# A change to a kernel

A Trainium2 kernel in raw Bass for eight cores. Each change is traced through the code before it is run; then its result is given, and at the end why.

## The inputs

From the reference program:

~~~python
kernel_name = 'mk_seq_preln_d1_jaxref_1024_ed2715'
def setup_inputs(seed: int = 0):
    np.random.seed(seed)
    _w = jnp.asarray
    def _L0_attn_setup():
        import jax, jax.numpy as jnp
        import numpy as np
        B, S, E, H = (2, 2048, 1024, 16)
        D = E // H
        key = jax.random.key(seed)
        ks = jax.random.split(key, 8)
        hidden_states = jax.random.normal(ks[0], (B, S, E), dtype=jnp.float32)
        Wq = jax.random.normal(ks[1], (E, E), dtype=jnp.float32) * 0.02
        Wk = jax.random.normal(ks[2], (E, E), dtype=jnp.float32) * 0.02
        Wv = jax.random.normal(ks[3], (E, E), dtype=jnp.float32) * 0.02
        bq = jnp.zeros((E,), jnp.float32)
        bk = jnp.zeros((E,), jnp.float32)
        bv = jnp.zeros((E,), jnp.float32)
        eye = jnp.eye(E, dtype=jnp.float32)
        Wfq = eye + jax.random.normal(ks[4], (E, E), dtype=jnp.float32) * 0.02
        Wfk = eye + jax.random.normal(ks[5], (E, E), dtype=jnp.float32) * 0.02
        bfq = jnp.zeros((E,), jnp.float32)
        bfk = jnp.zeros((E,), jnp.float32)
        return dict(hidden_states=hidden_states, Wq=Wq, bq=bq, Wk=Wk, bk=bk, Wv=Wv, bv=bv, Wfq=Wfq, bfq=bfq, Wfk=Wfk, bfk=bfk)
    _L0_attn_in = _L0_attn_setup()
    def _L0_ffn_setup():
        import jax, jax.numpy as jnp
        import numpy as np
        HIDDEN = 1024
        INNER = 4096
        def _weight_quant(w):
            scale = 1.0 / jnp.clip(jnp.mean(jnp.abs(w)), 1e-05)
            wq = jnp.clip(jnp.round(w * scale), -1.0, 1.0) / scale
            return w + jax.lax.stop_gradient(wq - w)
        def _act_quant(x):
            scale = 127.0 / jnp.clip(jnp.max(jnp.abs(x), axis=-1, keepdims=True), 1e-05)
            xq = jnp.clip(jnp.round(x * scale), -128.0, 127.0) / scale
            return x + jax.lax.stop_gradient(xq - x)
        def _bitlinear(x, w):
            return jnp.einsum('bsi,oi->bso', _act_quant(x), _weight_quant(w))
        key = jax.random.key(seed)
        k0, k1, k2, k3 = jax.random.split(key, 4)
        x = jax.random.normal(k0, (4, 2048, HIDDEN), dtype=jnp.float32)
        w_gate = jax.random.normal(k1, (INNER, HIDDEN), dtype=jnp.float32) / np.sqrt(HIDDEN)
        w_up = jax.random.normal(k2, (INNER, HIDDEN), dtype=jnp.float32) / np.sqrt(HIDDEN)
        w_down = jax.random.normal(k3, (HIDDEN, INNER), dtype=jnp.float32) / np.sqrt(INNER)
        return {'x': x, 'w_gate': w_gate, 'w_up': w_up, 'w_down': w_down}
    _L0_ffn_in = _L0_ffn_setup()
    _d = {
        "L0_attn_hidden_states": _L0_attn_in["hidden_states"],
        "L0_attn_Wq": _L0_attn_in["Wq"],
        "L0_attn_bq": _L0_attn_in["bq"],
        "L0_attn_Wk": _L0_attn_in["Wk"],
        "L0_attn_bk": _L0_attn_in["bk"],
        "L0_attn_Wv": _L0_attn_in["Wv"],
        "L0_attn_bv": _L0_attn_in["bv"],
        "L0_attn_Wfq": _L0_attn_in["Wfq"],
        "L0_attn_bfq": _L0_attn_in["bfq"],
        "L0_attn_Wfk": _L0_attn_in["Wfk"],
        "L0_attn_bfk": _L0_attn_in["bfk"],
        "L0_ffn_w_gate": _L0_ffn_in["w_gate"],
        "L0_ffn_w_up": _L0_ffn_in["w_up"],
        "L0_ffn_w_down": _L0_ffn_in["w_down"],
    }
    _x0 = _d["L0_attn_hidden_states"]
    _d["L0_attn_hidden_states"] = jax.random.normal(jax.random.fold_in(jax.random.key(seed), 1), (4, 4096, 1024), dtype=_x0.dtype)
    del _x0
    return _d
~~~

## The kernel

This version passes the check below. Parts that the changes do not touch are left out, as marked.

~~~python
import numpy as np
import ml_dtypes
import concourse.bass as bass
import concourse.mybir as mybir
from concourse.bass_utils import run_bass_kernel_spmd
from contextlib import ExitStack
F32 = mybir.dt.float32
F16 = mybir.dt.float16
BF16 = mybir.dt.bfloat16
I32 = mybir.dt.int32
F8 = mybir.dt.float8e4
AX = mybir.AxisListType.X
ALU = mybir.AluOpType
ACTF = mybir.ActivationFunctionType
bfd = ml_dtypes.bfloat16
D = 1024
CH = D // 128
DI = 4096
NPAIR = 8
PSTR = 130
EPS = 1e-5
TQ = 16
TKV = 32
NQ = TQ * 128
ROUND32 = 12582912.0
ROUND16 = 1536.0
DEFER = 5
NE = 8
NWST = 4
NWF = 3
NP1 = 10
NTAIL = 4
NRET = 3
NPRE = 3
LAG = 3
NXF = 6
class Queue:
    def __init__(self, e, sems):
        self.e, self.sems, self.met, self.held, self.n = e, sems, {}, None, 0
    def wait_ge(self, name, value):
        if value <= self.met.get(name, 0):
            return
        self.met[name] = value
        if self.held:
            self.e.wait_ge(*self.held)
        self.held = (self.sems[name], value)
    def put(self, inst, done=None, by=1):
        if self.held:
            inst.wait_op(self.held[0], self.held[1], "sem-ge")
            self.held = None
        if done:
            inst.then_inc(self.sems[done], by)
        return inst
    def tick(self, inst, own):
        self.put(inst, own)
        self.n += 1
        return self.n
    def after(self, own, n):
        self.wait_ge(own, n)
SEMS = """
ids b8 bfk bfq bv dX0 dX1 dX2 dX3 dF4 dF5
dS0 dS1 dS2 dS3 dS4 dS5 dS6 dS7 dW0 dW1 dW2 dW3
dR013 dR014 dR015 dR113 dR114 dR115 dE0 dE1 dE2 dE3 dE4 dL0 dL1
dH0 dH1 dG00 dG01 dG02 dG10 dG11 dG12 dY0 dY1 dY2 dY3 dY4 dY5
XT V CK BK K KV Q CQ MN ctx AT G U down
dve memset mv XH XTe VRv CKv castv TK MK TQ MQ rz CQe BKe brep msum mean scale
deq kvsv rden cm x2 mv2 xc r2 mxr f2 sgu aqT h hmx hs hc y
act r r2a VRa CKa casta EK VE VC EQ unit kvsa aq16 silu hq
xb usc hr
""".split()
def build_nc():
    nc = bass.Bass("TRN2", target_bir_lowering=False,
                   dynamic_dma_scratch_size=1024)
    def ext(name, shape, dt=F32):
        return nc.dram_tensor(name, shape, dt, kind="ExternalInput")
# ... lines 76 to 82 left out
    y_out = nc.dram_tensor("y", [NQ, D], F32, kind="ExternalOutput")
    s_eq = nc.dram_tensor("s_eq", [TQ * D, 128], BF16, kind="Internal")
    s_hq = nc.dram_tensor("s_hq", [TQ * DI, 128], BF16, kind="Internal")
    top = [1152]
    def region(size):
        top[0] += size
        assert top[0] <= 229344, top[0]
        return top[0] - size
    def sb(name, n, dt, off):
        return nc.alloc_sbuf_tensor_at(name, [128, n], dt, offset=off)
    rSM = region(4352)
    rWG, rWU, rWC = region(32768), region(32768), region(32768)
    rWV, rXR, rLG = region(16384), region(16384), region(8192)
    rXT, rXH, rVS = region(16384), region(6144), region(4160)
    rBB, rKV, rTM = region(8192), region(2112), region(4096)
    rBV, rEL, rWS = region(4096), region(2048), region(8192 * NWST)
    rHQ = region(4096)
    rJK = rSM + 2304
    identb = sb("identb", 128, BF16, rSM)
    identh = sb("identh", 128, F16, rSM + 256)
    ones = sb("ones", 128, F32, rSM + 512)
    b8 = sb("b8", 2 * CH, F32, rSM + 1024)
    cst = sb("cst", 8, F32, rSM + 1088)
    absc = sb("absc", 48, F32, rSM + 1152)
    msum = sb("msum", 16, F32, rSM + 1344)
    bnst = sb("bnst", 4 * 12, F32, rSM + 1408)
    mv = sb("mv", 4 * 2, F32, rSM + 1600)
    rr = sb("rr", 4, F32, rSM + 1632)
    nm = sb("nm", 8, F32, rSM + 1664)
    zk = sb("zk", 2, F32, rSM + 1696)
    rz = sb("rz", 2, F32, rSM + 1728)
    ks = sb("ks", 8, F32, rSM + 1760)
    rden = sb("rden", 16, F32, rSM + 1792)
    bn2 = sb("bn2", 12, F32, rSM + 1856)
    mv2 = sb("mv2", 2, F32, rSM + 1920)
    l2 = sb("l2", 16, F32, rSM + 1952)
    hmx = sb("hmx", 8, F32, rSM + 2016)
    hsc = sb("hsc", 32, F32, rSM + 2176)
    nw = sb("nw", 2, F32, rSM + 2112)
    lnv = sb("lnv", 4, F32, rSM + 2144)
    wnat = sb("wnat", CH * D, BF16, rWG)
    wfT = sb("wfT", CH * D, BF16, rWG + 16384)
    wg8 = sb("wg8", CH * DI, F8, rWG)
    stage = sb("stage", 8 * D, F32, rWU)
# ... lines 127 to 131 left out
    vra = sb("vra", 4 * D, F32, rWC)
    vrb = [sb(f"vrb{k}", D, F32, o) for k, o in enumerate(
        [rLG + 4096, rBV, rTM, rBB + 4096])]
    hmid = sb("hmid", DI, F32, rWV)
    xr = sb("xr", 4 * D, F32, rXR)
    lg = sb("lg", 2 * D, F32, rLG)
    hqs = sb("hqs", DI, BF16, rLG)
    xTs = [sb(f"xT{k}", D, BF16, o) for k, o in enumerate(
        [rXT, rXT + 2048, rXT + 4096, rXT + 6144, rXT + 8192, rXT + 10240,
         rHQ, rHQ + 2048])]
    eqs = [sb(f"eq{k}", D, BF16, o) for k, o in enumerate(
        [rHQ, rXT + 10240, rXT + 12288, rXT + 14336, rHQ + 2048])]
    NEQ = len(eqs)
    brep = sb("brep", 2 * CH * 128, BF16, rXT + 12288)
    silu = sb("silu", 2 * 512, F32, rXT + 8192)
    hqTa = sb("hqTa", DI, BF16, rXT)
    hqTb = sb("hqTb", DI, BF16, rBB)
    hqTc = sb("hqTc", 2 * D, BF16, rXT + 12288)
    hqTd = sb("hqTd", 2 * D, BF16, rHQ)
    xhs = [sb("xh", D, BF16, rXH), sb("xh_odd", D, BF16, rXH + 2048)]
    ek = sb("ek", 2 * D, BF16, rXH + 2048)
    aqT = sb("aqT", 2 * D, BF16, rXH)
    aq16 = sb("aq16", D, F16, rXH + 4096)
    vst = sb("vst", 2 * NPAIR * PSTR, BF16, rVS)
    eld = [sb("eld0", D, BF16, rEL), sb("eld1", D, BF16, rVS)]
    bkc = sb("bkc", D, F32, rBB)
# ... lines 158 to 165 left out
    def hqT_at(t, c):
        if t % 3 < 2:
            b = (hqTa, hqTb)[t % 3]
        else:
            b, c = (hqTc, hqTd)[c // 16], c % 16
        return b, c * 128
    def xf(t, a=0, b=D):
        s = t % NXF
        r = xr if s < 4 else xr2
        s = s % 4
        return r[:, s * D + a:s * D + b]
    def xh_of(i):
        return xhs[i % 2 if i < NE else 0]
    def xT_of(i):
        return xTs[i if i < NE else (i - NE) % 5]
    def vraw(i):
        return vra[:, i * D:(i + 1) * D] if i < 4 else vrb[i - 4][...]
    st = ExitStack()
    ps = st.enter_context(nc.psum_tensor("ps", [128, 4096], F32))
    S = {n: st.enter_context(nc.semaphore(n)) for n in SEMS}
    AB = [ps[:, 0:1024], ps[:, 1024:2048]]
    G = [ps[:, 0:512], ps[:, 512:1024]]
    U = [ps[:, 1024:1536], ps[:, 1536:2048]]
    T = ps[:, 2048:2560]
    Tb, Th = T.bitcast(BF16), T.bitcast(F16)
    KB = [ps[:, 2560:3072], ps[:, 3072:3584], ps[:, 3584:4096]]
    def bank4(i):
        return ps[:, 1024 * i:1024 * i + 512].bitcast(BF16)
    wnat3 = wnat[...].rearrange("p (j d) -> p j d", d=D)
    def rows(name, j, dst):
        return (name, j, w_in[name].ap()[j * 128:(j + 1) * 128, :],
                lambda s: s, dst[:, j * D:(j + 1) * D])
    def block(b, h):
        return ("wk", 2 * b + h,
                w_in["wk"].ap()[h * 512:(h + 1) * 512,
                                b * 256:(b + 1) * 256]
                .rearrange("(j p) c -> p j c", p=128),
                lambda s: s.rearrange("p (j c) -> p j c", c=256),
                wnat3[:, 4 * h:4 * h + 4, b * 256:(b + 1) * 256])
# ... lines 205 to 209 left out
    NC = len(pieces)
    NV = 24
    piece_no = {(c[0], c[1]): n for n, c in enumerate(pieces)}
    EARLY = (NV, NV + 1, NV + 2, NV + 4)
    def slot_of(n):
        return stage[:, (n % 8) * D:(n % 8 + 1) * D]
    def on_dve(n):
        return n >= 8 and (n % 2 == 0 if n < NV else n % 4 != 3)
# ... lines 218 to 221 left out
    def cast_of(name, j):
        return cast_at[piece_no[name, j]]
    WI = [wg_in, wu_in, wd_in]
    def unit_src(w, u):
        if w < 2:
            c, h = u // 2, u % 2
            return WI[w].ap()[c * 128:(c + 1) * 128, h * 2048:(h + 1) * 2048]
        return wd_in.ap()[u * 256:(u + 1) * 256, :].rearrange(
            "(c p) i -> p c i", p=128)
    def unit_dst(w, u):
        return (wg8, wu8, wd8)[w][:, u * 2048:(u + 1) * 2048]
# ... lines 233 to 240 left out
    NA = len(units)
    units += [(1, 2, u) for u in range(NP1, 16)] + [(2, 2, u) for u in range(16)]
    unit_no = {k: n for n, k in enumerate(units)}
    NU = len(units)
# ... lines 245 to 247 left out
    slot_len = [4 + (4 if i >= NE else 0) +
                (4 if i in cq_slot or TQ <= i < TKV - DEFER else 0)
                for i in range(TKV - 2)]
    slot_units = {i: [] for i in range(TKV)}
    for n in range(NPRE, NA):
        want = sum(slot_len[:4]) + (n + 1 - NPRE) * sum(slot_len[4:]) / (
            NA - NPRE)
        slot_units[next(i for i in range(TKV - 2) if sum(
            slot_len[:i + 1]) >= want - 1e-6)].append(n)
    slot_of_unit = {n: i for i, l in slot_units.items() for n in l}
    mean_at = {slot_of_unit[unit_no[1, w, 15]] + 2: w for w in range(2)}
    ffn_units = {}
    n1 = NA
    n1 += NTAIL
    for t, at_oc in enumerate([(1, 2, 5, 6, 7), (2, 3, 4, 5, 6, 7), (2, 3, 4, 5, 6, 7), (2,)]):
        ffn_units[t] = {oc: n1 + k for k, oc in enumerate(at_oc)}
        n1 += len(at_oc)
    assert n1 == NU
    wslot_of, k = [], 0
    for n, (p_, w, u) in enumerate(units):
        if w < 2 and u in kept:
            wslot_of.append(None)
        else:
# ... lines 271 to 287 left out
    def wslot(n):
        s = wslot_of[n]
        if s is None:
            k = units[n][2] - 16 + NRET
            return keep[units[n][1]][:, k * 2048:(k + 1) * 2048]
        return wst[:, s * 2048:(s + 1) * 2048]
    def start_unit(q, n):
        p_, w, u = units[n]
        dst = wslot(n)
        if w == 2:
            dst = dst.rearrange("p (c i) -> p c i", i=D)
        if wslot_of[n] is None:
            if w == 0:
                q.wait_ge("CQ", 9)
            else:
                q.wait_ge(*cast_at[NC - 1])
                q.wait_ge(*cast_at[NC - 2])
        elif prev_in_slot[n] is not None:
            q.wait_ge("unit", prev_in_slot[n] + 1)
        q.put(q.e.dma_start(dst, unit_src(w, u)), loaded[n][0], 16)
# ... lines 308 to 321 left out
    seq.append(("Q", late_q[2]))
    bank_of = {k: n % 2 for n, k in enumerate(seq)}
    bank_of["Q", late_q[3]], bank_of["Q", late_q[4]] = 0, 1
    def raw_done(i):
        return ("VRv", 1) if i == 2 else ("VRa", i + 1 if i < 2 else i)
    def cke_done(m):
        return ("CKv" if m % 2 == 0 else "CKa", m // 2 + 1)
    def x_done(i):
        return f"dX{i % 4}", 16 * (i // 4 + 1)
    def x2in_done(t):
        s = t % NXF
        return ((f"dX{s}", 16 * (8 + t // NXF + 1)) if s < 4 else
                (f"dF{s}", 16 * (t // NXF + 1)))
    def y_done(t):
        return f"dY{t % NXF}", 16 * (t // NXF + 1)
    def eqs_done(t):
        return f"dE{t % NEQ}", 16 * (t // NEQ + 1)
    def eld_done(t):
        return f"dL{t % 2}", 16 * (t // 2 + 1)
    def ctx_bank(t, part):
        return KB[part] if t <= LAG + 1 else (KB[0], T, KB[0])[part]
    lg1 = lg[:, D:2 * D]
    lq_at = {t: lg1 for t in range(TQ - DEFER + 1)}
    lq_at[late_q[1]] = lg[:, 0:D]
    lq_at[late_q[2]] = hmid[:, 2 * D:3 * D]
    lq_at[late_q[3]] = lg1
    lq_at[late_q[4]] = hmid[:, 3 * D:4 * D]
    def xsrc(i):
        t, src = (i, x_oth) if i < TQ else (i - TQ, x_own)
        return src.ap()[t * 128:(t + 1) * 128, :]
    def tensor(e):
# ... lines 353 to 355 left out
        def product(key, lhs, rhs, freed):
            b = bank_of[key]
            pe.wait_ge(*free[b])
            free[b] = freed
            for h in range(2):
                for c in range(CH):
                    pe.put(e.matmul(AB[b][:, 512 * h:512 * h + 512], lhs(c),
                                    rhs[:, c * D + 512 * h:c * D + 512 * h + 512],
                                    start=(c == 0), stop=(c == CH - 1)),
                           key[0] if h == 1 and c == CH - 1 else None)
        def x_lhs(i):
            x = xT_of(i)
            return lambda c: x[:, c * 128:c * 128 + 128]
        def col_lhs(m):
            return lambda c: wnat[:, c * D + m * 128:c * D + m * 128 + 128]
        def brep_lhs(k):
            return lambda c: brep[:, k * D + c * 128:k * D + c * 128 + 128]
        def transposes(i, out):
            pe.wait_ge("XH", i + 1)
            pe.wait_ge("ids", 32)
            for c in range(CH):
                pe.put(e.transpose(out[:, c * 128:(c + 1) * 128],
                                   xh_of(i)[:, c * 128:(c + 1) * 128], identb[...]),
                       "XT" if c == CH - 1 else None)
        def v4(i, j):
            pe.wait_ge("XTe", i + 1)
            pe.wait_ge(*cast_of("wvT", j))
            for h in range(2):
                pe.put(e.matmul(
                    ps[:, 1024 * i + 512 * h:1024 * i + 512 * h + 512],
                    xT_of(i)[:, j * 128:j * 128 + 128],
                    wv[:, j * D + 512 * h:j * D + 512 * h + 512],
                    start=(j == 0), stop=(j == CH - 1)),
                    "V" if h == 1 and j == CH - 1 else None)
        def xt(i):
            pe.wait_ge(*t_free[0])
            transposes(i, Tb)
            t_free[0] = ("XTe", i + 1)
# ... lines 394 to 406 left out
        def k_(i):
            pe.wait_ge("XTe", i + 1)
            pe.wait_ge(*cke_done(7))
            pe.wait_ge(*cke_done(6))
            product(("K", i), x_lhs(i), wck, ("TK", i + 1))
        def v_(i):
            pe.wait_ge("XTe", i + 1)
            product(("V", i), x_lhs(i), wv,
                    raw_done(i) if i < NE else ("VC", i + 1))
        def q_(t):
            pe.wait_ge("CQe", 8)
            product(("Q", t), x_lhs(TQ + t), wcq, ("TQ", t + 1))
        def mean(w):
            pe.wait_ge("msum", order_of_scale[w])
            pe.wait_ge(*t_free[0])
            pe.put(e.matmul(T[:, 0:1], ones[...], msum[:, w:w + 1], start=True,
                            stop=True), "MN")
            t_free[0] = ("mean", order_of_scale[w])
# ... lines 425 to 485 left out
        q_(late_q[1])
        def ctx(t, part, bank):
            prs = range(3 * part, min(3 * part + 3, NPAIR))
            pe.wait_ge("kvsv", 1)
            pe.wait_ge("kvsa", 1)
            pe.wait_ge(*eld_done(t))
            for k, pr in enumerate(prs):
                pe.put(e.matmul(
                    bank[:, PSTR * k:PSTR * k + PSTR],
                    eld[t % 2][:, pr * 128:pr * 128 + 128],
                    kvs[:, pr * PSTR:pr * PSTR + PSTR],
                    start=(k == 0), stop=(pr in (2, 5, 7))),
                    "ctx" if pr in (2, 5, 7) else None)
        def aq_transposes(t):
            pe.wait_ge(*t_free[0])
            pe.wait_ge("aq16", t + 1)
            for c in range(CH):
                pe.put(e.transpose(Th[:, c * 128:(c + 1) * 128],
                                   aq16[:, c * 128:(c + 1) * 128], identh[...]),
                       "AT" if c == CH - 1 else None)
            t_free[0] = ("aqT", t + 1)
        def down(t, h):
            if t:
                pe.wait_ge("y", 2 * (t - 1) + h + 1)
            else:
                pe.wait_ge("cm", 3 * (LAG + 1) + 2 + h)
            for c in range(32):
                b, o = hqT_at(t, c)
                pe.wait_ge(f"dG{c // 16}{t % 3}", 16 * (t // 3 + 1))
                pe.wait_ge("unit", unit_no[2, 2, c // 2] + 1)
                pe.put(e.matmul(
                    KB[1 + h], b[:, o:o + 128],
                    wd8[:, c * D + 512 * h:c * D + 512 * h + 512],
                    start=(c == 0), stop=(c == 31)),
                    "down" if c == 31 else None)
        def half(t, oc, out, w8, done):
            a = aqT[:, (t % 2) * D:(t % 2 + 1) * D]
            for c in range(CH):
                pe.put(e.matmul(
                    out, a[:, c * 128:c * 128 + 128],
                    w8[:, c * DI + 512 * oc:c * DI + 512 * oc + 512],
                    start=(c == 0), stop=(c == CH - 1)),
                    done if c == CH - 1 else None)
        for p in range(3):
            ctx(0, p, KB[p])
        q_(late_q[2])
        q_(late_q[3])
        q_(late_q[4])
        aq_transposes(0)
        for t in range(TQ):
            if 0 < t <= LAG:
                pe.wait_ge("cm", 3 * t + 3)
                for k in range(3):
                    ctx(t + 1, k, KB[k])
            for oc in range(8):
                b = oc % 2
                k = 8 * t + oc
# ... lines 543 to 548 left out
                half(t, oc, G[b], wg8, "G")
                if k < 2:
                    pe.wait_ge("TQ", late_q[4] + 1)
                else:
                    pe.wait_ge("h", k - 1)
                half(t, oc, U[b], wu8, "U")
                if t == 0 and oc == 4:
                    mean(2)
                if oc == 0 and (t == 0 or LAG < t < TQ - 1):
                    pe.wait_ge("cm", 3 * t + 3)
                    ctx(t + 1, 0, KB[0])
                    if t == 0:
                        ctx(t + 1, 1, KB[1])
                        ctx(t + 1, 2, KB[2])
                    else:
                        pe.wait_ge(*t_free[0])
                        ctx(t + 1, 1, T)
                        t_free[0] = ("cm", 3 * (t + 1) + 2)
                if LAG < t < TQ - 1 and oc == 1:
                    pe.wait_ge("cm", 3 * (t + 1) + 1)
                    ctx(t + 1, 2, KB[0])
                if t + 1 < TQ and oc == 6:
                    aq_transposes(t + 1)
            if t >= LAG:
                down(t - LAG, 0)
                down(t - LAG, 1)
        for t in range(TQ - LAG, TQ):
            down(t, 0)
            down(t, 1)
    def sync(e):
        sp = Queue(e, S)
        def load(sem, out, in_):
            sp.put(e.dma_start(out, in_), sem, 16)
        def load_x(i):
            if i >= 4:
                sp.wait_ge("XH", i - 3)
            load(x_done(i)[0], xr[:, (i % 4) * D:(i % 4 + 1) * D], xsrc(i))
        def load_bias(n, dst):
            load(n, dst[...], b_in[n].ap().rearrange("(a d) -> a d", a=1)
                 .broadcast_to([128, D]))
        def load_piece(n):
            if n >= 8:
                sp.wait_ge(*cast_at[n - 8])
            load(f"dS{n % 8}", pieces[n][3](slot_of(n)), pieces[n][2])
        load_x(0)
# ... lines 594 to 611 left out
        for n in range(4):
            start_unit(sp, n)
        for n in range(NV, NV + 8):
            load_piece(n)
        start_unit(sp, 4)
        def load_xf(t):
            if t < 4:
                sp.wait_ge("XH", TKV - 3 + t)
            elif t < NXF:
                sp.wait_ge("unit", last_x + 1)
            else:
                sp.wait_ge(*y_done(t - NXF))
            load(x2in_done(t)[0], xf(t), xsrc(TQ + t))
        for i in range(TKV):
            if i < 2:
                for n in range(NV + 8 + 4 * i, NV + 12 + 4 * i):
                    load_piece(n)
            if i == NE:
                sp.wait_ge("VE", 8)
                load_bias("bfq", bqc)
                load_bias("bv", bvb)
            if 4 <= i < TKV - 4:
                load_x(i + 4)
            elif i >= TKV - 4:
# ... lines 636 to 639 left out
        def load_eld(t):
            if t >= 2:
                sp.wait_ge("ctx", 3 * (t - 2) + 3)
            elif t == 1:
                sp.wait_ge("KV", TKV)
            sp.wait_ge(*eqs_done(t))
            sp.put(e.dma_start(eld[t % 2][...],
                               s_eq.ap()[t * D:(t + 1) * D, :], transpose=True),
                   eld_done(t)[0], 16)
        def store_y(t):
            sp.wait_ge("y", 2 * t + 2)
            sp.put(e.dma_start(y_out.ap()[t * 128:(t + 1) * 128, :], xf(t)),
                   y_done(t)[0], 16)
        def hq_rows(t, h):
            o = t * DI + 2048 * h
            return s_hq.ap()[o:o + 2048, :]
        def hq_out(t):
            for h in range(2):
                sp.wait_ge("hq", 4 * t + 2 * h + 2)
                sp.put(e.dma_start(
                    hq_rows(t, h).rearrange("(c n) k -> n c k", n=128),
                    hqs[:, 2048 * h:2048 * h + 2048].rearrange(
                        "p (c k) -> p c k", k=128)), f"dH{h}", 16)
        def hq_back(t):
            for h in range(2):
                if t >= 3:
                    sp.wait_ge("down", 2 * (t - 3) + 2)
                sp.wait_ge("Q", TQ)
                sp.wait_ge("EQ", TQ - 1)
                for k in range(NEQ):
                    sp.wait_ge(*eqs_done(TQ - 1 - k))
                sp.wait_ge(f"dH{h}", 16 * (t + 1))
                b, o = hqT_at(t, 16 * h)
                sp.put(e.dma_start(b[:, o:o + 2048], hq_rows(t, h),
                                   transpose=True), f"dG{h}{t % 3}", 16)
        load_eld(0)
        for n in range(NA, NA + NWF):
            start_unit(sp, n)
        load_eld(1)
        load_xf(4)
        load_xf(5)
        for t in range(TQ):
            if t + 2 < TQ:
                load_eld(t + 2)
            if t:
                hq_out(t - 1)
            if t == 3:
                hq_back(0)
            if t == 4:
                hq_back(1)
            if t >= 4:
                hq_back(t - 2)
            if t > LAG:
                store_y(t - 1 - LAG)
            if NXF <= t + 2 < TQ:
                load_xf(t + 2)
        hq_back(TQ - 2)
        hq_out(TQ - 1)
        hq_back(TQ - 1)
        for t in range(TQ - 1 - LAG, TQ):
            store_y(t)
        for t in range(TQ - NXF, TQ):
            sp.wait_ge(*y_done(t))
        sp.put(e.nop())
    def vector(e):
        v = Queue(e, S)
        def cast(n):
            name, j, _, view, out = pieces[n]
            v.wait_ge(f"dS{n % 8}", 16 * (n // 8 + 1))
            if n >= NV:
                v.wait_ge("BK", 1)
            v.put(e.tensor_copy(out, view(slot_of(n))), "castv")
# ... lines 712 to 731 left out
        def xt_out(i):
            v.wait_ge("XT", i + 1)
            v.put(e.tensor_copy(xT_of(i)[...], bank4(i) if i < 4 else Tb), "XTe")
# ... lines 735 to 744 left out
        def tq(t):
            v.wait_ge("Q", t + 1)
            v.wait_ge("CQe", 9)
            if 0 < t <= TQ - DEFER:
                v.wait_ge("EQ", t)
            elif t == late_q[1]:
                v.wait_ge("EK", TKV)
            elif t == late_q[3]:
                v.wait_ge("EQ", late_q[0] + 1)
            v.put(e.tensor_tensor(lq_at[t], AB[bank_of["Q", t]], bqc[...],
                                  op=ALU.add), "TQ")
        def mq(t):
            v.wait_ge("TQ", t + 1)
            if t >= 6:
                v.wait_ge("EQ", t - 5)
            v.put(e.reduce_max(nm[:, 2 + t % 6:3 + t % 6], lq_at[t], axis=AX,
                               negate=True), "MQ")
        def cke(m):
            v.wait_ge("CK", m + 1)
            v.put(e.tensor_copy(wck[:, m * D:(m + 1) * D],
                                AB[bank_of["CK", m]]), "CKv")
        def cqe(m):
            b = AB[bank_of["CQ", m]]
            v.wait_ge("CQ", m + 1)
            if m < 8:
                v.wait_ge("VE", m // 2 + 1)
                v.put(e.tensor_copy(wcq[:, m * D:(m + 1) * D], b), "CQe")
            else:
                v.wait_ge("bfq", 16)
                v.put(e.tensor_tensor(bqc[...], bqc[...], b, op=ALU.add), "CQe")
        def mean1(w):
            v.wait_ge("unit", unit_no[1, w, 15] + 1)
            v.put(e.reduce_sum(msum[:, w:w + 1], absc[:, 16 * w:16 * w + 16],
                               axis=AX), "msum")
        def mean2(w):
            v.wait_ge("MN", order_of_scale[w])
            v.put(e.tensor_scalar(
                msum[:, 12 + w:13 + w], T[:, 0:1], 1.0 / (D * DI), EPS,
                op0=ALU.mult, op1=ALU.max), "mean")
            v.wait_ge("mean", order_of_scale[w])
            v.put(e.reciprocal(msum[:, 4 + w:5 + w], msum[:, 12 + w:13 + w]),
                  "scale")
            v.put(e.tensor_scalar(
                msum[:, 8 + w:9 + w], msum[:, 12 + w:13 + w],
                1.0 / 127.0 if w < 2 else 1.0, None, op0=ALU.mult), "deq")
# ... lines 790 to 866 left out
        tq(late_q[0])
        v.wait_ge("KV", TKV)
        pv = KB[0][:, 0:3 * PSTR].rearrange("p (c k) -> p c k", k=PSTR)
        kv = kvs[:, 0:3 * PSTR].rearrange("p (c k) -> p c k", k=PSTR)
# ... lines 871 to 878 left out
        tq(late_q[1])
        def ctx(t, part, bank):
            npr = 3 if part < 2 else 2
            r = rden[:, 6 * part:6 * part + 2 * npr]
            pv = bank[:, 0:npr * PSTR].rearrange("p (c k) -> p c k", k=PSTR)
            o = tmp[:, 384 * part:384 * part + npr * 128]
            x2 = xf(t, 384 * part, 384 * part + npr * 128)
            n = 3 * t + part + 1
            v.wait_ge("ctx", n)
            v.put(e.reciprocal(r.rearrange("p (c k) -> p c k", k=2),
                               pv[:, :, 128:130]), "rden")
            v.wait_ge("rden", n)
            v.put(e.tensor_tensor(
                o.rearrange("p (c h k) -> p c h k", h=2, k=64),
                pv[:, :, 0:128].rearrange("p c (h k) -> p c h k", k=64),
                r.rearrange("p (c h k) -> p c h k", h=2, k=1)
                .broadcast_to([128, npr, 2, 64]), op=ALU.mult), "cm")
            v.wait_ge("cm", n)
            v.wait_ge("xb", t + 1)
            v.put(e.tensor_tensor(x2, x2, o, op=ALU.add), "x2")
        def ln2a(t):
            x2 = xf(t)
            v.wait_ge("x2", 3 * t + 3)
            for h in range(2):
                k = v.tick(e.bn_stats(bn2[:, 6 * h:6 * h + 6],
                                      x2[:, 512 * h:512 * h + 512]), "dve")
            v.after("dve", k)
            v.put(e.bn_aggr(mv2[...], bn2[...]), "mv2")
            v.wait_ge("mv2", t + 1)
            if t:
                v.wait_ge("aq16", t)
            v.put(e.tensor_scalar(tmp[...], x2, mv2[:, 0:1], None,
                                  op0=ALU.subtract), "xc")
# ... lines 912 to 962 left out
        def aqt(t):
            s = t % 2
            v.wait_ge("AT", t + 1)
            v.put(e.tensor_scalar(aqT[:, s * D:(s + 1) * D], Th, -ROUND16, None,
                                  op0=ALU.add), "aqT")
# ... lines 968 to 975 left out
        aqt(0)
        tq(late_q[4])
        mq(late_q[3])
        mq(late_q[4])
        def y_(t, h):
            x2 = xf(t, 512 * h, 512 * h + 512)
            d = 8 * (t % 4)
            if h == 0:
                v.wait_ge("hc", t + 1)
                v.wait_ge("deq", 3)
                k = v.tick(e.tensor_scalar(
                    hsc[:, d + 3:d + 4], hsc[:, d + 1:d + 2], msum[:, 10:11],
                    None, op0=ALU.mult), "dve")
                v.after("dve", k)
            v.wait_ge("down", 2 * t + h + 1)
            v.put(e.scalar_tensor_tensor(
                x2, KB[1 + h], hsc[:, d + 3:d + 4], x2, op0=ALU.mult,
                op1=ALU.add), "y")
        def h_(t, oc):
            s, s2, k = 8 * (t % 2), 4 * (t % 2), oc // 2
            n = 8 * t + oc + 1
            v.wait_ge("U", n)
            v.wait_ge("silu", n)
            v.wait_ge("sgu", 2 * t + 2)
            if t:
                v.wait_ge("hq", 4 * (t - 1) + k + 1)
            elif k > 1:
                v.wait_ge("EQ", late_q[2 * k - 2] + 1)
            v.put(e.scalar_tensor_tensor(
                hmid[:, 512 * oc:512 * oc + 512], U[oc % 2], l2[:, s + 6:s + 7],
                silu[:, (oc % 2) * 512:(oc % 2) * 512 + 512],
                op0=ALU.mult, op1=ALU.mult), "h")
            if oc % 2:
                v.wait_ge("h", n)
                v.put(e.tensor_reduce(
                    hmx[:, s2 + k:s2 + k + 1], hmid[:, D * k:D * k + D],
                    axis=AX, op=ALU.max, apply_absolute_value=True), "hmx")
        def h_scale(t):
            s, s2 = 8 * (t % 4), 4 * (t % 2)
            v.wait_ge("hmx", 4 * t + 4)
            k = v.tick(e.tensor_reduce(hsc[:, s:s + 1], hmx[:, s2:s2 + 4],
                                       axis=AX, op=ALU.max), "dve")
            v.after("dve", k)
            v.put(e.tensor_scalar(hsc[:, s + 1:s + 2], hsc[:, s:s + 1], EPS,
                                  1.0 / 127.0, op0=ALU.max, op1=ALU.mult), "hc")
            v.wait_ge("hc", t + 1)
            v.put(e.reciprocal(hsc[:, s + 2:s + 3], hsc[:, s + 1:s + 2]), "hs")
        for t in range(TQ):
            if 0 < t <= LAG:
                for k in range(3):
                    ctx(t + 1, k, ctx_bank(t + 1, k))
            for oc in range(8):
                h_(t, oc)
                if t == 0 and oc == 4 - 1:
                    mean1(2)
                if t == 0 and oc == 4:
                    mean2(2)
                if t + 1 < TQ:
                    if oc == 0 and not 0 < t <= LAG:
                        ctx(t + 1, 0, ctx_bank(t + 1, 0))
                        ctx(t + 1, 1, ctx_bank(t + 1, 1))
                    if oc == 1 and not 0 < t <= LAG:
                        ctx(t + 1, 2, ctx_bank(t + 1, 2))
                    if oc == 2:
                        ln2a(t + 1)
                    if oc == 3:
                        ln2b(t + 1)
                    if oc == 4:
                        ln2c(t + 1)
                    if oc == 6:
                        aqt(t + 1)
            h_scale(t)
            if t >= LAG:
                y_(t - LAG, 0)
                y_(t - LAG, 1)
        for t in range(TQ - LAG, TQ):
            y_(t, 0)
            y_(t, 1)
    def scalar(e):
        a = Queue(e, S)
        last_junk = [0]
        def rstd(i):
            s = i % 4
            a.wait_ge("memset", 4)
            a.wait_ge("mv", i + 1)
            k = a.tick(e.activation(lnv[:, s:s + 1], mv[:, 2 * s + 1:2 * s + 2],
                                    ACTF.Ln, bias=cst[:, 0:1], scale=1.0), "act")
            a.after("act", k)
            a.put(e.activation(rr[:, s:s + 1], lnv[:, s:s + 1], ACTF.Exp,
                               bias=0.0, scale=-0.5), "r")
        def cast(n):
            name, j, _, view, out = pieces[n]
            a.wait_ge(f"dS{n % 8}", 16 * (n // 8 + 1))
            if n >= NV:
                a.wait_ge("BK", 1)
            a.put(e.activation(out, view(slot_of(n)), ACTF.Copy, bias=0.0,
                               scale=1.0), "casta")
        def v_raw(i):
            b = (ps[:, 1024 * i:1024 * i + 1024] if i < 4 else
                 AB[bank_of["V", i]])
            a.wait_ge("V", i + 1)
            a.put(e.activation(vraw(i), b, ACTF.Copy, bias=0.0, scale=1.0),
                  "VRa")
        def cke(m):
            a.wait_ge("CK", m + 1)
            a.put(e.activation(wck[:, m * D:(m + 1) * D], AB[bank_of["CK", m]],
                               ACTF.Copy, bias=0.0, scale=1.0), "CKa")
        def unit(n):
            p_, w, u = units[n]
            b = wslot(n)
            if p_ == 1:
                k = 16 * w + u
                a.wait_ge(*loaded[n])
                if wslot_of[n] is None and last_junk[0]:
                    a.wait_ge("unit", last_junk[0])
                a.put(e.activation(
                    junk[...] if wslot_of[n] is None else b, b, ACTF.Abs,
                    bias=0.0, scale=1.0, accum_out=absc[:, k:k + 1],
                    saturate=False), "unit")
                if wslot_of[n] is None:
                    last_junk[0] = n + 1
                return
            a.wait_ge("usc", scaled[n])
            if w == 0 and u == 16 - NRET:
                a.wait_ge("CQ", 9)
            if w == 1 and u == 16 - NRET:
                a.wait_ge(*cast_at[NC - 1])
                a.wait_ge(*cast_at[NC - 2])
            if w == 2 and u == 0:
                a.wait_ge("Q", TQ)
            a.put(e.activation(unit_dst(w, u), b, ACTF.Sign, bias=cst[:, 1:2],
                               scale=1.0, saturate=False), "unit")
# ... lines 1108 to 1140 left out
        def ek_(i):
            a.wait_ge("MK", i + 1)
            if i >= 2:
                a.wait_ge("KV", i - 1)
            a.put(e.activation(
                ek[:, (i % 2) * D:(i % 2 + 1) * D], lg[:, 0:D], ACTF.Exp,
                bias=nm[:, i % 2:i % 2 + 1], scale=1.0,
                accum_out=zk[:, i % 2:i % 2 + 1]), "EK")
        def ve(i):
# ... lines 1150 to 1163 left out
            a.put(e.activation(
                o[:, :, 128:129],
                rz[:, s:s + 1].rearrange("p (c k) -> p c k", c=1)
                .broadcast_to([128, NPAIR, 1]), ACTF.Copy, bias=0.0,
                scale=1.0), "VC")
        def eq_(t):
            k = t % NEQ
            if t >= NEQ:
                a.wait_ge(*eqs_done(t - NEQ))
            else:
                a.wait_ge("CQ", 9)
            a.wait_ge("MQ", t + 1)
            a.put(e.activation(
                eqs[k][...], lq_at[t], ACTF.Exp,
                bias=nm[:, 2 + t % 6:3 + t % 6], scale=1.0), "EQ")
            a.wait_ge("EQ", t + 1)
            a.put(e.dma_start(
                s_eq.ap()[t * D:(t + 1) * D, :].rearrange(
                    "(c n) k -> n c k", n=128),
                eqs[k][...].rearrange("p (c k) -> p c k", k=128)), f"dE{k}", 16)
        def tail_unit(k):
            unit(NA + k)
            start_unit(a, NA + k + NWF)
        ek_(0)
        ek_(1)
        for i in range(TKV):
            us = slot_units[i]
            ve(i)
# ... lines 1192 to 1211 left out
        tail_unit(0)
        a.wait_ge("KV", TKV)
        a.wait_ge("memset", 4)
        for b in (1, 2):
# ... lines 1216 to 1237 left out
        def aq(t):
            s = 8 * (t % 2)
            a.wait_ge("f2", t + 1)
            if t:
                a.wait_ge("AT", t)
            a.put(e.activation(aq16[...], tmp[...], ACTF.Copy, bias=ROUND16,
                               scale=l2[:, s + 4:s + 5]), "aq16")
# ... lines 1245 to 1248 left out
        def silu_(t, oc):
            s, n = 8 * (t % 2), 8 * t + oc + 1
            a.wait_ge("sgu", 2 * t + 1)
            if n > 2:
                a.wait_ge("h", n - 2)
            elif n == 2:
                a.wait_ge(*eqs_done(late_q[0]))
            else:
                a.wait_ge("Q", late_q[2] + 1)
            a.wait_ge("G", n)
            a.put(e.activation(
                silu[:, (oc % 2) * 512:(oc % 2) * 512 + 512], G[oc % 2],
                ACTF.Silu, bias=0.0, scale=l2[:, s + 5:s + 6]), "silu")
        def hq_(t, g):
            if t:
                a.wait_ge(f"dH{g // 2}", 16 * t)
            else:
                a.wait_ge("EQ", TQ - 1)
            a.wait_ge("hr", 4 * t + g + 1)
            a.put(e.activation(
                hqs[:, g * D:(g + 1) * D], hmid[:, g * D:(g + 1) * D],
                ACTF.Copy, bias=-ROUND32, scale=1.0), "hq")
        for t in range(TQ):
            us = ffn_units.get(t, {})
            for oc in range(8):
                if 0 < t <= LAG and oc < 2:
                    hq_(t - 1, 2 * oc)
                    silu_(t, oc)
                    hq_(t - 1, 2 * oc + 1)
                else:
                    silu_(t, oc)
                if t + 1 < TQ and oc == 5:
                    aq(t + 1)
                if oc in us:
                    unit(us[oc])
                    if us[oc] + NWF < NU:
                        start_unit(a, us[oc] + NWF)
            if t >= LAG:
                for g in range(4):
                    hq_(t, g)
    def gpsimd(e):
        g = Queue(e, S)
        def unit(n):
            p_, w, u = units[n]
            if p_ == 1:
                return
            b = wslot(n)
            if wslot_of[n] is None:
                g.wait_ge("unit", unit_no[1, w, u] + 1)
            else:
                g.wait_ge(*loaded[n])
            g.wait_ge("scale", order_of_scale[w])
            g.put(e.tensor_scalar(b, b, msum[:, 4 + w:5 + w], ROUND32,
                                  op0=ALU.mult, op1=ALU.add), "usc")
        def x_bias(t):
            g.wait_ge("bv", 16)
            g.wait_ge(*x2in_done(t))
            g.put(e.tensor_tensor(xf(t), xf(t), bvb[...], op=ALU.add), "xb")
        def h_round(t, k):
            o = hmid[:, k * D:(k + 1) * D]
            s = 8 * (t % 4) + 2
            g.wait_ge("hs", t + 1)
            g.put(e.tensor_scalar(o, o, hsc[:, s:s + 1], ROUND32, op0=ALU.mult,
                                  op1=ALU.add), "hr")
        for i in range(TKV):
            for n in slot_units[i]:
                unit(n)
        x_bias(0)
        x_bias(1)
        for t in range(TQ):
            if t:
                for k in range(4):
                    h_round(t - 1, k)
            if t + 2 < TQ:
                x_bias(t + 2)
            for n in ffn_units.get(t, {}).values():
                unit(n)
        for k in range(4):
            h_round(TQ - 1, k)
# ... lines 1328 to 1335 left out
def _layouts(inputs):
    def f32(n):
        return np.asarray(inputs[n], np.float32)
    hs = f32("L0_attn_hidden_states")
    B, S, _ = hs.shape
# ... lines 1341 to 1366 left out
def kernel(**inputs):
    nc = build_nc()
    res = run_bass_kernel_spmd(nc, _layouts(inputs), core_ids=list(range(8)))
    B, S, E = inputs["L0_attn_hidden_states"].shape
    out = np.empty((B, S, E), np.float32)
    half = S // 2
    for c in range(2 * B):
        b, h = c // 2, c % 2
        out[b, h * half:(h + 1) * half] = res.results[c]["y"]
    return out
~~~

## The check

Each version is built for the chip and then run in the instruction-level simulator with its race detector on. The run must end, and the outputs must be finite and agree with the reference within bounds. A version can fail by a data race, a semaphore race, a deadlock, NaN or inf, wrong values, a read of memory that it has not written, or a refusal by the build. The simulator fills memory that was never written with NaN and refuses most reads of bytes that still belong to an earlier tile.

## Change 1, to the kernel above

~~~diff
--- before.py
+++ after.py
@@ -28,11 +28,12 @@
 NE = 8
 NWST = 4
 NWF = 3
-NP1 = 10
+NP1 = 0
 NTAIL = 4
 NRET = 3
 NPRE = 3
 LAG = 3
+FD = 4
 NXF = 6
 class Queue:
     def __init__(self, e, sems):
@@ -61,7 +62,7 @@
 ids b8 bfk bfq bv dX0 dX1 dX2 dX3 dF4 dF5
 dS0 dS1 dS2 dS3 dS4 dS5 dS6 dS7 dW0 dW1 dW2 dW3
 dR013 dR014 dR015 dR113 dR114 dR115 dE0 dE1 dE2 dE3 dE4 dL0 dL1
-dH0 dH1 dG00 dG01 dG02 dG10 dG11 dG12 dY0 dY1 dY2 dY3 dY4 dY5
+dH0 dH1 dG00 dG01 dG02 dG10 dG11 dG12 dY0 dY1 dY2 dY3 dY4 dY5 dXone dYone
 XT V CK BK K KV Q CQ MN ctx AT G U down
 dve memset mv XH XTe VRv CKv castv TK MK TQ MQ rz CQe BKe brep msum mean scale
 deq kvsv rden cm x2 mv2 xc r2 mxr f2 sgu aqT h hmx hs hc y
@@ -90,7 +91,7 @@
         return top[0] - size
     def sb(name, n, dt, off):
         return nc.alloc_sbuf_tensor_at(name, [128, n], dt, offset=off)
-    rSM = region(4352)
+    rSM = region(4608)
     rWG, rWU, rWC = region(32768), region(32768), region(32768)
     rWV, rXR, rLG = region(16384), region(16384), region(8192)
     rXT, rXH, rVS = region(16384), region(6144), region(4160)
@@ -117,7 +118,7 @@
     mv2 = sb("mv2", 2, F32, rSM + 1920)
     l2 = sb("l2", 16, F32, rSM + 1952)
     hmx = sb("hmx", 8, F32, rSM + 2016)
-    hsc = sb("hsc", 32, F32, rSM + 2176)
+    hsc = sb("hsc", 64, F32, rSM + 4352)
     nw = sb("nw", 2, F32, rSM + 2112)
     lnv = sb("lnv", 4, F32, rSM + 2144)
     wnat = sb("wnat", CH * D, BF16, rWG)
@@ -142,12 +143,15 @@
     eqs = [sb(f"eq{k}", D, BF16, o) for k, o in enumerate(
         [rHQ, rXT + 10240, rXT + 12288, rXT + 14336, rHQ + 2048])]
     NEQ = len(eqs)
+    def eq_buf(t):
+        return xT_of(TQ + t) if t > TQ - DEFER else eqs[t % NEQ]
     brep = sb("brep", 2 * CH * 128, BF16, rXT + 12288)
     silu = sb("silu", 2 * 512, F32, rXT + 8192)
     hqTa = sb("hqTa", DI, BF16, rXT)
     hqTb = sb("hqTb", DI, BF16, rBB)
     hqTc = sb("hqTc", 2 * D, BF16, rXT + 12288)
     hqTd = sb("hqTd", 2 * D, BF16, rHQ)
+    xone = sb("xone", D, F32, rXT + 12288)
     xhs = [sb("xh", D, BF16, rXH), sb("xh_odd", D, BF16, rXH + 2048)]
     ek = sb("ek", 2 * D, BF16, rXH + 2048)
     aqT = sb("aqT", 2 * D, BF16, rXH)
@@ -169,8 +173,12 @@
         else:
             b, c = (hqTc, hqTd)[c // 16], c % 16
         return b, c * 128
+    def turn(t):
+        return t - 1 if t > 1 else 0
     def xf(t, a=0, b=D):
-        s = t % NXF
+        if t == 1:
+            return xone[:, a:b]
+        s = turn(t) % NXF
         r = xr if s < 4 else xr2
         s = s % 4
         return r[:, s * D + a:s * D + b]
@@ -259,7 +267,7 @@
     ffn_units = {}
     n1 = NA
     n1 += NTAIL
-    for t, at_oc in enumerate([(1, 2, 5, 6, 7), (2, 3, 4, 5, 6, 7), (2, 3, 4, 5, 6, 7), (2,)]):
+    for t, at_oc in enumerate([(1, 2, 3, 5, 6, 7), (2, 3, 4, 5, 6, 7), (2, 3, 4, 5, 6, 7), (2, 3, 4, 5, 6, 7), (2, 3, 4, 5)]):
         ffn_units[t] = {oc: n1 + k for k, oc in enumerate(at_oc)}
         n1 += len(at_oc)
     assert n1 == NU
@@ -329,17 +337,23 @@
     def x_done(i):
         return f"dX{i % 4}", 16 * (i // 4 + 1)
     def x2in_done(t):
-        s = t % NXF
-        return ((f"dX{s}", 16 * (8 + t // NXF + 1)) if s < 4 else
-                (f"dF{s}", 16 * (t // NXF + 1)))
+        if t == 1:
+            return "dXone", 16
+        s, k = turn(t) % NXF, turn(t) // NXF
+        return ((f"dX{s}", 16 * (8 + k + 1)) if s < 4 else
+                (f"dF{s}", 16 * (k + 1)))
     def y_done(t):
-        return f"dY{t % NXF}", 16 * (t // NXF + 1)
+        if t == 1:
+            return "dYone", 16
+        return f"dY{turn(t) % NXF}", 16 * (turn(t) // NXF + 1)
     def eqs_done(t):
         return f"dE{t % NEQ}", 16 * (t // NEQ + 1)
     def eld_done(t):
         return f"dL{t % 2}", 16 * (t // 2 + 1)
     def ctx_bank(t, part):
-        return KB[part] if t <= LAG + 1 else (KB[0], T, KB[0])[part]
+        return KB[part] if t <= FD + 1 else (KB[0], T, KB[0])[part]
+    def downs(t):
+        return () if t < FD else range(FD - LAG + 1) if t == FD else (t - LAG,)
     lg1 = lg[:, D:2 * D]
     lq_at = {t: lg1 for t in range(TQ - DEFER + 1)}
     lq_at[late_q[1]] = lg[:, 0:D]
@@ -508,7 +522,7 @@
             if t:
                 pe.wait_ge("y", 2 * (t - 1) + h + 1)
             else:
-                pe.wait_ge("cm", 3 * (LAG + 1) + 2 + h)
+                pe.wait_ge("cm", 3 * (FD + 1) + 2 + h)
             for c in range(32):
                 b, o = hqT_at(t, c)
                 pe.wait_ge(f"dG{c // 16}{t % 3}", 16 * (t // 3 + 1))
@@ -533,7 +547,7 @@
         q_(late_q[4])
         aq_transposes(0)
         for t in range(TQ):
-            if 0 < t <= LAG:
+            if 0 < t <= FD:
                 pe.wait_ge("cm", 3 * t + 3)
                 for k in range(3):
                     ctx(t + 1, k, KB[k])
@@ -552,9 +566,9 @@
                 else:
                     pe.wait_ge("h", k - 1)
                 half(t, oc, U[b], wu8, "U")
-                if t == 0 and oc == 4:
+                if t == 2 and oc == 1:
                     mean(2)
-                if oc == 0 and (t == 0 or LAG < t < TQ - 1):
+                if oc == 0 and (t == 0 or FD < t < TQ - 1):
                     pe.wait_ge("cm", 3 * t + 3)
                     ctx(t + 1, 0, KB[0])
                     if t == 0:
@@ -564,14 +578,14 @@
                         pe.wait_ge(*t_free[0])
                         ctx(t + 1, 1, T)
                         t_free[0] = ("cm", 3 * (t + 1) + 2)
-                if LAG < t < TQ - 1 and oc == 1:
+                if FD < t < TQ - 1 and oc == 1:
                     pe.wait_ge("cm", 3 * (t + 1) + 1)
                     ctx(t + 1, 2, KB[0])
                 if t + 1 < TQ and oc == 6:
                     aq_transposes(t + 1)
-            if t >= LAG:
-                down(t - LAG, 0)
-                down(t - LAG, 1)
+            for d in downs(t):
+                down(d, 0)
+                down(d, 1)
         for t in range(TQ - LAG, TQ):
             down(t, 0)
             down(t, 1)
@@ -615,12 +629,15 @@
             load_piece(n)
         start_unit(sp, 4)
         def load_xf(t):
-            if t < 4:
-                sp.wait_ge("XH", TKV - 3 + t)
-            elif t < NXF:
+            k = turn(t)
+            if t == 1:
+                sp.wait_ge(*eqs_done(2 * NEQ - 3))
+            elif k < 4:
+                sp.wait_ge("XH", TKV - 3 + k)
+            elif k < NXF:
                 sp.wait_ge("unit", last_x + 1)
             else:
-                sp.wait_ge(*y_done(t - NXF))
+                sp.wait_ge(*y_done(t - NXF if t > NXF + 1 else 0))
             load(x2in_done(t)[0], xf(t), xsrc(TQ + t))
         for i in range(TKV):
             if i < 2:
@@ -664,6 +681,8 @@
             for h in range(2):
                 if t >= 3:
                     sp.wait_ge("down", 2 * (t - 3) + 2)
+                if t == 2 and h == 0:
+                    sp.wait_ge(*y_done(1))
                 sp.wait_ge("Q", TQ)
                 sp.wait_ge("EQ", TQ - 1)
                 for k in range(NEQ):
@@ -683,16 +702,17 @@
                 load_eld(t + 2)
             if t:
                 hq_out(t - 1)
-            if t == 3:
+            if t == FD:
                 hq_back(0)
-            if t == 4:
                 hq_back(1)
-            if t >= 4:
-                hq_back(t - 2)
-            if t > LAG:
-                store_y(t - 1 - LAG)
+            for d in downs(t - 1):
+                store_y(d)
             if NXF <= t + 2 < TQ:
                 load_xf(t + 2)
+            if t == FD + 1:
+                hq_back(2)
+            if t > FD:
+                hq_back(t - 2)
         hq_back(TQ - 2)
         hq_out(TQ - 1)
         hq_back(TQ - 1)
@@ -979,7 +999,7 @@
         mq(late_q[4])
         def y_(t, h):
             x2 = xf(t, 512 * h, 512 * h + 512)
-            d = 8 * (t % 4)
+            d = 8 * (t % 8)
             if h == 0:
                 v.wait_ge("hc", t + 1)
                 v.wait_ge("deq", 3)
@@ -1011,7 +1031,7 @@
                     hmx[:, s2 + k:s2 + k + 1], hmid[:, D * k:D * k + D],
                     axis=AX, op=ALU.max, apply_absolute_value=True), "hmx")
         def h_scale(t):
-            s, s2 = 8 * (t % 4), 4 * (t % 2)
+            s, s2 = 8 * (t % 8), 4 * (t % 2)
             v.wait_ge("hmx", 4 * t + 4)
             k = v.tick(e.tensor_reduce(hsc[:, s:s + 1], hmx[:, s2:s2 + 4],
                                        axis=AX, op=ALU.max), "dve")
@@ -1021,20 +1041,20 @@
             v.wait_ge("hc", t + 1)
             v.put(e.reciprocal(hsc[:, s + 2:s + 3], hsc[:, s + 1:s + 2]), "hs")
         for t in range(TQ):
-            if 0 < t <= LAG:
+            if 0 < t <= FD:
                 for k in range(3):
                     ctx(t + 1, k, ctx_bank(t + 1, k))
             for oc in range(8):
                 h_(t, oc)
-                if t == 0 and oc == 4 - 1:
+                if t == 2 and oc == 1 - 1:
                     mean1(2)
-                if t == 0 and oc == 4:
+                if t == 2 and oc == 1:
                     mean2(2)
                 if t + 1 < TQ:
-                    if oc == 0 and not 0 < t <= LAG:
+                    if oc == 0 and not 0 < t <= FD:
                         ctx(t + 1, 0, ctx_bank(t + 1, 0))
                         ctx(t + 1, 1, ctx_bank(t + 1, 1))
-                    if oc == 1 and not 0 < t <= LAG:
+                    if oc == 1 and not 0 < t <= FD:
                         ctx(t + 1, 2, ctx_bank(t + 1, 2))
                     if oc == 2:
                         ln2a(t + 1)
@@ -1045,9 +1065,9 @@
                     if oc == 6:
                         aqt(t + 1)
             h_scale(t)
-            if t >= LAG:
-                y_(t - LAG, 0)
-                y_(t - LAG, 1)
+            for d in downs(t):
+                y_(d, 0)
+                y_(d, 1)
         for t in range(TQ - LAG, TQ):
             y_(t, 0)
             y_(t, 1)
@@ -1174,13 +1194,13 @@
                 a.wait_ge("CQ", 9)
             a.wait_ge("MQ", t + 1)
             a.put(e.activation(
-                eqs[k][...], lq_at[t], ACTF.Exp,
+                eq_buf(t)[...], lq_at[t], ACTF.Exp,
                 bias=nm[:, 2 + t % 6:3 + t % 6], scale=1.0), "EQ")
             a.wait_ge("EQ", t + 1)
             a.put(e.dma_start(
                 s_eq.ap()[t * D:(t + 1) * D, :].rearrange(
                     "(c n) k -> n c k", n=128),
-                eqs[k][...].rearrange("p (c k) -> p c k", k=128)), f"dE{k}", 16)
+                eq_buf(t)[...].rearrange("p (c k) -> p c k", k=128)), f"dE{k}", 16)
         def tail_unit(k):
             unit(NA + k)
             start_unit(a, NA + k + NWF)
@@ -1271,7 +1291,7 @@
         for t in range(TQ):
             us = ffn_units.get(t, {})
             for oc in range(8):
-                if 0 < t <= LAG and oc < 2:
+                if 0 < t <= FD and oc < 2:
                     hq_(t - 1, 2 * oc)
                     silu_(t, oc)
                     hq_(t - 1, 2 * oc + 1)
@@ -1283,7 +1303,7 @@
                     unit(us[oc])
                     if us[oc] + NWF < NU:
                         start_unit(a, us[oc] + NWF)
-            if t >= LAG:
+            if t >= FD:
                 for g in range(4):
                     hq_(t, g)
     def gpsimd(e):
@@ -1306,7 +1326,7 @@
             g.put(e.tensor_tensor(xf(t), xf(t), bvb[...], op=ALU.add), "xb")
         def h_round(t, k):
             o = hmid[:, k * D:(k + 1) * D]
-            s = 8 * (t % 4) + 2
+            s = 8 * (t % 8) + 2
             g.wait_ge("hs", t + 1)
             g.put(e.tensor_scalar(o, o, hsc[:, s:s + 1], ROUND32, op0=ALU.mult,
                                   op1=ALU.add), "hr")
~~~

### Trace

1. The diff in order.
   - `NP1` goes 10→0, and `FD = 4` is new. Semaphores `dXone` and `dYone` are added.
   - `rSM` grows by 256 B, and `hsc` has 64 floats at `rSM + 4352`.
   - `eq_buf` sends `t > 11` to `xT_of(TQ + t)`.
   - `xone` is 4096 B at `rXT + 12288`. `turn` renumbers the `xf` slots.
   - `ffn_units` is a longer table. `x2in_done` and `y_done` follow `turn`.
   - `ctx_bank`, `downs` and the PE `ctx`, `down` and `mean(2)` places move to `FD`.
   - `load_xf` gets new waits. `hq_back` waits for `y_done(1)`, and the SP loop is reordered.
   - DVE: `hsc` goes modulo 8, `mean1`/`mean2` move to t = 2, and `y_` follows `downs`.
   - ACT: `eq_buf` is used in the exp and its store, and `hq_` follows `FD`. Pool: `hsc` goes modulo 8.

2. Space. 1152 + 4608 + 98304 + 40960 + 26688 + 14400 + (4096+2048+32768) + 4096 = 229120, against 229344. It fits. `hsc` takes `rSM+4352..4608`, past the old end of the region, so it meets no printed neighbour.

3. Unit counts. `units` gains 16 + 16 = 32 after `NA`. The tail takes 4 and the table 6+6+6+6+4 = 28, so `assert n1 == NU` holds. Unit (1,2,15) is `NA+15`, the last of t = 1. `mean1(2)` at t = 2, oc 0 waits `unit` for it, so ACT has already been given it. PE `mean(2)` follows U at t = 2, oc 1, and DVE `mean2` follows `h_(2,1)`. The first phase-2 unit, `NA+16`, comes at t = 2, oc 2, after `scale`. Pool reaches it after `h_round(1)` and `x_bias(4)`. No cycle. T is free by `aqT` 3, and `t_free` becomes the `mean` wait that `aq_transposes(3)` obeys.

4. Weight slots. `start_unit(a, n + 3)` waits for the unit that held the slot before. If the slots turn by four that is `n-1`, already issued on ACT. The slot assignment is in left-out lines and is not guessed at. Units `NA+28..31` run at t = 4, oc 2 to 5, before `down(0)` needs `unit_no[2,2,15]`.

5. PSUM. Are the banks of PE and DVE the same for `ctx`? `ctx_bank` gives `KB[part]` up to t = 5. PE writes `ctx(t+1, k, KB[k])` for t = 1..4, so up to 5, and T from 6 on. They agree. `down(0, h)` waits `cm` ≥ 17 and 18, which are parts 1 and 2 of `ctx(5)`, the last readers of KB[1] and KB[2]. `down(1, 0)` waits `y` 1, and DVE issues `y_(0,·)` directly after `h_scale(4)`. Closed.

6. `downs`: t = 4 gives 0, 1; t = 5 gives 2; t = 15 gives 12; the tail takes 13, 14, 15. Every tile comes once, on PE and DVE alike. On SP, `downs(t-1)` at t = 5 stores 0 and 1, at t = 15 stores 11, and the tail stores 12 to 15. `hsc` modulo 8 keeps tile 0 until `y_(0)` at t = 4.

7. Is there a deadlock on SP? At t = 4: `load_eld(6)` waits `ctx` 15 (PE at t = 3), `hq_out(3)` waits `hq` 16 (ACT at t = 4, oc < 2), then `hq_back(0)` and `hq_back(1)`. At t = 5: `hq_out(4)` needs `hq_(4)` at the end of ACT's t = 4, then the stores of 0 and 1, then `load_xf(7)` on `y_done(0)`, then `hq_back(2)` on `y_done(1)`, whose store is already issued, then `hq_back(3)` on `down` 2. Pool's `x_bias(7)` comes after `h_round(4)`. Everything advances.

8. `xf` slots. Tiles 0, 2..6 take slots 0..5, tile 1 takes `xone`. Tile 7 (turn 6) takes slot 0 after `y_done(0)`. Tile 8 takes slot 1 after `y_done(2)`, whose turn is 1. Tile 15 has turn 14, slot 2, after `y_done(9)`, turn 8, slot 2. The final waits cover tiles 10 to 15, which are slots 3,4,5,0,1,2. `dYone` is waited for by `hq_back(2)`. Correct.

9. `eq_buf` for t = 12..15 is `xT_of(28..31)`, `xTs[0..3]`. Each exp follows `MQ`, `TQ` and so `Q` of the same tile, the last printed reader of that x tile. The Trainium skill states that matmuls complete in program order. `hqTa` lands there only after all of `eqs_done(11..15)`. Tile 11 stays in `eqs[1]`, which `silu` number 2 waits for. Closed.

10. `xone` covers `rXT+12288..16384`. Who else has these bytes? `brep` (read before `CQ` 9), `eqs[2]` at 12288 and `eqs[3]` at 14336, and `hqTc`, guarded by `y_done(1)`. With `eq_buf`, the last users are t = 7 for `eqs[2]` and t = 8 for `eqs[3]`. The load of tile 1 does `sp.wait_ge(*eqs_done(2 * NEQ - 3))`, which is `eqs_done(7)` = `dE2` ≥ 32. That closes the first half only. What closes the second half?

11. `eq_(8)` writes `eqs[3]` and starts `dma_start(s_eq..., eq_buf(8))` on ACT's queue, counted in `dE3` to 32. Who waits for `dE3` ≥ 32? `eq_(13)` does (`eqs_done(t - NEQ)`), on ACT, much later. `load_eld(8)` does, on SP, inside the t loop, after `load_xf(1)`. `hq_back` waits for later ones. SP reaches `load_xf(1)` presumably at i = 29, after `load_xf(0)` waited `XH` 29. That can order the exp of tile 8, since `tq(9)` waits `EQ` 9. It says nothing of the DMA that reads `eqs[3]`, since no printed DVE line waits on a `dE` count and the printed ACT wait for `dE3` ≥ 32, at `eq_(13)`, comes later.

12. Could the earlier store's completion stand for the later one? `dE2` at 32 covers tile 7's store, which is issued before tile 8's. The Trainium skill states that completion is not FIFO per issuing engine and that only the full semaphore count says a DMA has landed, so nothing follows for tile 8. The load is on SP's queue and the store on ACT's, which are not ordered either. So the DMA write to `rXT+14336..16384` and the store's read of those bytes have no printed edge. In time they lie several slots apart, so wrong values are unlikely, but the race is there for a detector that follows order. Left-out SP lines near the call could hold a wait; none that is printed does.

13. Weighing: counts, space, banks and the new loop order hold. The one open access is `load_xf(1)` into the upper half of `xone` against tile 8's `s_eq` store, with `dE3` unwaited. The forecast is a data race, with some chance of a pass if a left-out line orders the pair or the detector regards only overlap in time.

Verdict before the run: it fails with a data race (chance of passing: 22 in 100).

### Result

The version failed with a data race.

~~~text
RaceCondition: Single-core race (core 0)
WRITE(xone_102) without proper synchronization with prior op READ(eq3_94) that updates dE3 to 32, but this WRITE only waited on dE3 >= 16. Both are SDMA packets (numbered per (queue, engine) ring, over the whole run, in the order their producers registered them): prior is packets on HWDGE queue of Activation (qActDynamicHW) engines 0,1,2,3,4,5,6,7,8,9,10,11,12,13,14,15 (#14 on engine 0); current is packets on HWDGE queue of SP (qSPDynamicHW) engines 0,1,2,3,4,5,6,7,8,9,10,11,12,13,14,15 (#130 on engine 0): different DMA queues, and nothing but a waited semaphore orders packets across queues. R [cut]
Prior Instruction I-7367 : ACT DMACopy wait:S[EQ]>=9 out=[dt.bfloat16@s_eq_set+1048576:[[128, 128], [16384, 8], [1, 128]]] in=[dt.bfloat16@eq3_94_set:[[1024, 128], [128, 8], [1, 128]]] queue=qActDynamicHW mode=Copy oob_is_err=True cce_op=AluOpType.bypass single_packet=False ant_dge_precooked=True  update:S[dE3]+=16
Current Instruction I-8180 :  SP DMACopy wait:S[dE2]>=32 out=[dt.float32@xone_102_set:[[1024, 128], [1, 1024]]] in=[dt.float32@x_own_set+131072:[[1024, 128], [1, 1024]]] queue=qSPDynamicHW mode=Copy oob_is_err=True cce_op=AluOpType.bypass single_packet=False ant_dge_precooked=True  update:S[dXone]+=16
~~~

## Trying a fix

Steps 10 to 12 found it: I-7367 is tile 8's store from `eq3_94`, raising `dE3` to 32. I-8180 is `load_xf(1)` into `xone_102`, waiting `dE2` ≥ 32; its `dE3` knowledge is only 16. It also needs `eqs_done(8)`. The message is cut after "packets across queues".

~~~diff
--- before.py
+++ after.py
@@ -633,4 +633,5 @@
             if t == 1:
                 sp.wait_ge(*eqs_done(2 * NEQ - 3))
+                sp.wait_ge(*eqs_done(2 * NEQ - 2))
             elif k < 4:
                 sp.wait_ge("XH", TKV - 3 + k)
~~~

With `NEQ` = 5 the two waits are `dE2` ≥ 32 and `dE3` ≥ 32, so both halves of `xone` are free before the load. Tile 8's query uses x tile 24, whose load SP issued long before, so a cycle is unlikely. Space and counts stay as they are. The remaining risk is a second race hidden behind this one, in `xr2`, the weight slots or the left-out schedule with `NP1` at 0. Chance of passing: 80 in 100.

The patched version passed the check.

The run confirms that the added wait closes the reported race and that no other fault shows in this check; the patched version was not run on a chip. The patch cures the fault: SP now learns that tile 8's store has read `eqs[3]`. The load of tile 1, and what SP issues after it, now wait until that store has landed. The rest of the change is kept.

## Why change 1 failed

The rule that decides is on the Trainium skill's DMA page: only a waited completion semaphore orders DMAs on different queues. Before the change tile 1 was loaded into a slot of `xr` under an `XH` wait, away from the `eqs` buffers, and `hq_back` waited for the last store of every buffer before it wrote there.

On a chip nothing forbids the load from overwriting `eqs[3]` while the store still reads it, which would corrupt tile 8's part of `s_eq`. How far apart the two lie in time rests partly on left-out lines, and neither version was run on a chip.

The trace in hindsight. The forecast before the first run was right, and steps 10 to 12 decided it. Step 11's "presumably at i = 29" rested on left-out SP lines, and step 12 left open whether those lines held a wait; the message settles that none supplied the missing count. It also settles step 13's doubt whether only overlap in time would be reported. Step 4 left the slot assignment open, since its lines are left out; the patched version shows no fault there in this check. Step 1 is wrong in one detail: the diff moves `mean(2)` to t = 2, oc 1, as step 3 says, and not to `FD`; nothing later rests on it.

To carry over. When a new buffer is laid over several older buffers whose DMAs each count on their own semaphore, list the last DMA on every one of them and check that each write into the new buffer comes after the full count of every such DMA whose bytes it meets, by its own wait or by one that is ordered before it.
